# Two-layer graph neural network with edge messages, residuals and layer normalisation

A Trainium2 kernel in raw Bass, and a series of changes to it. Each change is traced through the code, then its result is given.

Each layer loops over passes of a 128-row node window and, inside a pass, over blocks of edges split into seven chunks. The tensor engine gathers node rows with one-hot matmuls and scatters messages into the PSUM accumulator `acc`. The vector, scalar and Pool engines build the one-hots and the messages, while SP issues most loads and keeps some layer-0 products in HBM for layer 1. Per-layer semaphores count blocks and chunks; many start at an offset of one ring, so that the first waits for a free slot succeed. Between the layers a node update, layer normalisation and a second high/low split prepare the table that layer 1 gathers from.

## The inputs

The reference program's inputs, by name, type and shape:

~~~text
x: float32 [3125, 16]
src: int32 [103125]
dst: int32 [103125]
edge_attr_16: float32 [103125, 16]
L0_gnn_W_tp: float32 [16, 16, 16]
L0_gnn_weight: float32 [16, 16]
L0_gnn_bias: float32 [16]
L1_gnn_kernel: float32 [16, 256]
L1_gnn_bias: float32 [256]
~~~

## The kernel

This version passes the check below. Parts that the changes do not touch are left out, as marked.

~~~python
import concourse.bass as bass
from concourse import mybir
from contextlib import ExitStack
def bass_gnn_resnorm_two_layers(
    nc: bass.Bass,
    x: bass.AP,
    src: bass.AP,
    dst: bass.AP,
    edge_T: bass.AP,
    tp_T: bass.AP,
    weight_T: bass.AP,
    bias0: bass.AP,
    kern: bass.AP,
    bias1: bass.AP,
    out: bass.AP,
):
    BF16 = mybir.dt.bfloat16
    F32, F16, I32, I16 = mybir.dt.float32, mybir.dt.float16, mybir.dt.int32, mybir.dt.int16
    U32 = mybir.dt.uint32
    ALU, ACT, AX = mybir.AluOpType, mybir.ActivationFunctionType, mybir.AxisListType
    ABSMAX = bass.bass_isa.ReduceOp.max
    N, C = x.shape
    E = src.shape[0]
    P = 125
    PF = 128
    T = 25
    BE = P * T
    NB = E // BE
    U = 3
    NJ = NB // U
    CHUNKS = [4, 4, 4, 4, 3, 3, 3]
    START = [sum(CHUNKS[:k]) for k in range(len(CHUNKS))]
    NK = len(CHUNKS)
    CM = max(CHUNKS)
    WIN = 128
    LO = 8
    HI = 392
    S = 32
    NP = HI * LO // S
    A = S // LO
    ACT_TILES = [[2, 1, 2, 1, 1, 1, 1], [2, 2, 2, 3, 2, 2, 2]]
    GATHER = [{1: range(T)}, {0: range(0, 13), 1: range(13, T)}]
    KEPT = [0, 1]
    POOL_SUMS = [6]
    DVE_SUMS = [k for k in range(NK) if k not in POOL_SUMS]
    POOL_ONE_HOTS = [5, 6]
    CR = U * NK
    assert NB * BE == E and NB % U == 0 and (U * NK) % 3 == 0 and NP * S == HI * LO >= N
    EW = BE * C // P
    R = 3 * C
    EXP, ONE = 0x7F800000, 1 << 23
    TOP = (127 + 14 + 127) * ONE
    X1S = float(2 ** 12)
    MSGX = 23
    dst16_d = nc.dram_tensor("dst16_scratch", [NB, BE], I16, kind="Internal").ap()
    w0_d = nc.dram_tensor("window_scratch", [2, NB], F32, kind="Internal").ap()
    xtab_d = [nc.dram_tensor(f"node_parts{l}", [NP * S + WIN, 2 * C], F16, kind="Internal").ap() for l in range(2)]
    nodes_d = nc.dram_tensor("nodes_kept", [NB, P, T * 2 * LO * 2 + 2 * T], F16, kind="Internal").ap()
    hoh_d = nc.dram_tensor("one_hots_kept", [NB, NK, P, HI], F16, kind="Internal").ap()
    ef_d = nc.dram_tensor("edge_parts", [R, E], BF16, kind="Internal").ap()
    ctx = ExitStack()
    with ctx:
        def sb(name, shape, dt):
            return ctx.enter_context(nc.sbuf_tensor(name, shape, dt))
        def sem(name):
            return ctx.enter_context(nc.semaphore(name))
# ... lines 67 to 83 left out
        NM = T * 2 * LO * 2
# ... lines 85 to 94 left out
        PROD, HALF = NK * CM * C * C, 3 * CM * C * C // 2
# ... lines 96 to 103 left out
        dstw = est[0:NB, :, :].rearrange("p u n -> p (u n)")
        dst32, dst16 = dstw[:, 0:2 * BE].bitcast(I32), dstw[:, 2 * BE:3 * BE].bitcast(I16)
        kst = sb("kst", [2 * R + 2, C * C], F16)
        kf = sb("kf", [2 * R + 2, C * C], F32)
        kh = sb("kh", [2 * R + 2, C * C], F16)
        kl = sb("kl", [2 * R + 2, C * C], F16)
        kw = sb("kw", [2 * R + 2, 2], F32)
        efr = sb("efr", [P, U, EW], F32)
        er1 = sb("er1", [P, EW], F32)
        er2 = sb("er2", [P, EW], F32)
        eparts = sb("eparts", [P, 3, EW], BF16)
        xn = sb("xn", [NP, S, C], F32)
        y = sb("y", [NP, S, C], F32)
        yd = sb("yd", [NP, S, C], F32)
        yq = sb("yq", [NP, S, C], F32)
        xpart = sb("xpart", [NP, S, 2, C], F16)
        st = sb("st", [NP, 4, S], F32)
        accs = sb("accs", [128, HI], F32)
        wtp = sb("wtp", [C, C, C], F32)
# ... lines 123 to 134 left out
        em = sb("em", [P, NB], F32)
        emx = sb("emx", [128, 2], F32)
        eme = sb("eme", [128, 1], I32)
        msc = sb("msc", [128, 2], I32)
        outs = sb("outs", [128, 1], F32)
        scf, invf, mscf = scl[:].bitcast(F32), inv[:].bitcast(F32), msc[:].bitcast(F32)
        ps = ctx.enter_context(nc.psum_tensor("ps", [128, 8, 512], F32))
        acc = ps[:, 0, 0:HI]
        G_SPLIT = 16
        s_in, s_dst, s_wts = sem("s_in"), sem("s_dst"), sem("s_wts")
        s_w0, s_wb, s_d16 = sem("s_w0"), sem("s_wb"), sem("s_d16")
        s_minmax, s_cast = sem("s_minmax"), sem("s_cast")
        s_pool = sem("s_pool")
        s_gp = sem("s_gp")
        s_mx, s_mxa, s_scale = sem("s_mx"), sem("s_mxa"), sem("s_scale")
        s_ready = sem("s_ready")
        s_ef, s_em, s_ema = sem("s_ef"), sem("s_em"), sem("s_ema")
        s_msc = sem("s_msc")
        s_xpart, s_xtab = sem("s_xpart"), sem("s_xtab")
        s_dv = sem("s_dv")
        s_wt, s_wrep = sem("s_wt"), sem("s_wrep")
        s_wblk = sem("s_wblk")
        s_acc0, s_accs = sem("s_acc0"), sem("s_accs")
        s_q, s_qd = sem("s_q"), sem("s_qd")
        s_var, s_std = sem("s_var"), sem("s_std")
        s_y, s_out = sem("s_y"), sem("s_out")
        s_sp_waits, s_pool_waits = sem("s_sp_waits"), sem("s_pool_waits")
        class Layer:
            def __init__(self, l):
                def slots(name):
                    return [sem(f"{name}{l}_{i}") for i in range(U)]
                self.l = l
                self.dst_in, self.src_in, self.edge_in = slots("dst_in"), slots("src_in"), slots("edge_in")
                self.win_in = slots("win_in")
                self.nodes_out, self.nodes_in = slots("nodes_out"), slots("nodes_in")
                self.kept_out = [sem(f"kept_out{l}_{k}") for k in range(NK)] if not l else None
                self.kept_in = [sem(f"kept_in{l}_{k}") for k in range(NK)] if l else None
                self.ef_in, self.ef_out = slots("ef_in"), slots("ef_out")
                self.zeroed = sem(f"zeroed{l}")
                self.rows_ready = sem(f"rows_ready{l}")
                self.woh_ready = sem(f"woh_ready{l}")
                self.lo_ready = sem(f"lo_ready{l}")
                self.hi_ready = sem(f"hi_ready{l}")
                self.e_high, self.e_mid = sem(f"e_high{l}"), sem(f"e_mid{l}")
                self.e_rest, self.e_split = sem(f"e_rest{l}"), sem(f"e_split{l}")
                self.e_max = sem(f"e_max{l}")
                self.mask_ready = sem(f"mask_ready{l}")
                self.gathered = sem(f"gathered{l}")
                self.g_copied = sem(f"g_copied{l}")
                self.abs_ready = sem(f"abs_ready{l}")
                self.hoh_act = sem(f"hoh_act{l}")
                self.hoh_pool = sem(f"hoh_pool{l}")
                self.v_ready = sem(f"v_ready{l}")
                self.scattered = sem(f"scattered{l}")
                self.b_ready = sem(f"b_ready{l}")
                self.prod_ready = sem(f"prod_ready{l}")
                self.half_ready = sem(f"half_ready{l}")
                self.quart_ready = sem(f"quart_ready{l}")
                self.eighth_ready = sem(f"eighth_ready{l}")
                self.msg_pool = sem(f"msg_pool{l}")
                self.msg_dve = sem(f"msg_dve{l}")
                self.mh_ready = sem(f"mh_ready{l}")
                self.ml_ready = sem(f"ml_ready{l}")
                self.moved = sem(f"moved{l}")
                self.acc_ready = sem(f"acc_ready{l}")
        L = [Layer(0), Layer(1)]
        def block_done(b):
            return b + (1 + U)
        def slot_free(b):
            return b + 1
        def chunk_done(q):
            return q + (1 + CR)
        def ring_free(q):
            return q + (1 + CR - NK)
        def banks_free(q):
            return q + (1 + CR - 3)
        def blocks_chunks_free(b):
            return b * NK + NK
        def among_done(n, k, some):
            return n * len(some) + (some.index(k) + 1 + len(some))
        def among_free(n, k, some):
            return n * len(some) + (some.index(k) + 1)
        def one_hot_done(n, k):
            return n * len(POOL_ONE_HOTS) + (POOL_ONE_HOTS.index(k) + 1 + U * len(POOL_ONE_HOTS))
        def passes(eng):
            return eng.value_load(npass[0:1, 0:1], min_val=1, max_val=(N + WIN - 1) // WIN)
# ... lines 221 to 226 left out
        def over_passes(eng, first, step):
            n = passes(eng)
            with eng.Fori(0, n) as r:
                first(r)
                each_block(eng, r, step)
        block = ctx.enter_context(nc.Block())
        @block.sync
        def _(sp):
            sp.dma_start(dst32, dst.rearrange("(b e) -> b e", b=NB)).then_inc(s_dst, 16)
            sp.wait_ge(s_pool, 1)
            sp.dma_start(xn[0:96, :, :], x[0:96 * S, :].rearrange("(p s) c -> p s c", s=S)).then_inc(s_in, 16)
            sp.dma_start(xn[96:97, :, :], x[96 * S:97 * S, :].rearrange("(p s) c -> p s c", s=S)).then_inc(s_in, 16)
            sp.dma_start(xn[97:98, 0:N - 97 * S, :], x[97 * S:N, :].rearrange("(p s) c -> p s c", p=1)).then_inc(s_in, 16)
            sp.dma_start(wtp[:], tp_T).then_inc(s_wts, 16)
            sp.dma_start(wtt[:], weight_T).then_inc(s_wts, 16)
            sp.dma_start(b0[:], bias0.rearrange("(p n) -> p n", p=1).broadcast_to([NP, C])).then_inc(s_wts, 16)
            for g in range(6):
                sp.dma_start(kf[g * C:(g + 1) * C, :], kern).then_inc(s_in, 16)
            for g in range(2):
                sp.dma_start(kf[2 * R + g:2 * R + g + 1, :], bias1.rearrange("(p n) -> p n", p=1)).then_inc(s_in, 16)
            sp.wait_ge(s_cast, 1)
            sp.dma_start(dst16_d, dst16).then_inc(s_d16, 16)
            sp.wait_ge(s_minmax, 1)
            sp.dma_start(w0_d.rearrange("k b -> b k"), w0s[:], allow_slow_non_contiguous=True).then_inc(s_w0, 16)
            sp.wait_ge(s_w0, 16)
            sp.dma_start(w0b[:].rearrange("p k b -> p (k b)"),
                         w0_d.rearrange("k b -> (k b)").rearrange("(o n) -> o n", o=1).broadcast_to([WIN, 2 * NB])
                         ).then_inc(s_wb, 16)
            sp.wait_ge(s_gp, 1)
            for l in range(2):
                sp.dma_start(xtab_d[l][NP * S:, :].rearrange("(p s) c -> p (s c)", s=16), zeros[0:WIN // 16, :]
                             ).then_inc(s_xtab, 16)
            sp.wait_ge(s_xpart, 1)
            sp.dma_start(xtab_d[0][0:NP * S, :].rearrange("(p s) c -> p (s c)", s=S),
                         xpart[:].rearrange("p s k c -> p (s k c)")).then_inc(s_xtab, 16)
            sp.wait_ge(s_d16, 16)
            sp.wait_ge(s_ready, 1)
            sp.wait_ge(s_xtab, 48)
            def load_dst(z, b, n, u, i):
                sp.wait_ge(z.woh_ready, slot_free(n))
                sp.sem_inc(s_sp_waits, 1)
                sp.dma_start(dstb[:, i, :], dst16_d[bass.ds(b, 1), :].broadcast_to([WIN, BE])
                             ).then_inc(z.dst_in[i], 16)
            def load_window(z, b, n, i):
                sp.wait_ge(z.gathered, slot_free(n))
                sp.sem_inc(s_sp_waits, 1)
                row = sp.value_load(wrow[z.l][0:1, bass.ds(b, 1)], min_val=0, max_val=NP * S)
                sp.dma_start(win[:, i, :], xtab_d[z.l][bass.ds(row, WIN), :]).then_inc(z.win_in[i], 16)
            def loads0(b, n, u, i):
                z = L[0]
                load_dst(z, b, n, u, i)
                sp.wait_ge(z.hi_ready, slot_free(n))
                sp.sem_inc(s_sp_waits, 1)
                sp.dma_start(srcr[:, i, :], src.rearrange("(b p t) -> b p t", b=NB, p=P)[bass.ds(b, 1), :, :]
                             .rearrange("o p t -> (o p) t")).then_inc(z.src_in[i], 16)
                sp.wait_ge(z.e_split, slot_free(n))
                sp.wait_ge(z.e_max, slot_free(n))
                sp.sem_inc(s_sp_waits, 1)
                sp.dma_start(efr[:, i, :], edge_T.rearrange("c e -> (c e)").rearrange("(b p n) -> b p n", b=NB, p=P)
                             [bass.ds(b, 1), :, :].rearrange("o p n -> (o p) n")).then_inc(z.ef_in[i], 16)
            def first0(r):
                sp.wait_ge(L[0].rows_ready, r * 2 + 2)
                sp.sem_inc(s_sp_waits, 1)
                for i in range(2):
                    loads0(i, r * NB + i, r * NJ, i)
                    load_window(L[0], i, r * NB + i, i)
            def step0(b, n, u, i, left):
                z = L[0]
                if left >= 2:
                    loads0(b + 2, n + 2, (u + 1 if i else u), (i + 2) % U)
                    load_window(z, b + 2, n + 2, (i + 2) % U)
                sp.wait_ge(z.mask_ready, block_done(n))
                sp.sem_inc(s_sp_waits, 1)
                sp.dma_start(nodes_d[bass.ds(b, 1), :, :].rearrange("o p n -> (o p) n"), nodes[:, i, :]
                             ).then_inc(z.nodes_out[i], 16)
                for k in range(NK):
                    sp.wait_ge(z.hoh_act, chunk_done(n * NK + k))
                    sp.sem_inc(s_sp_waits, 1)
                    sp.dma_start(hoh_d[bass.ds(b, 1), k, :, :].rearrange("o p n -> (o p) n"), hoh[:, k, 0, :]
                                 ).then_inc(z.kept_out[k], 16)
# ... lines 307 to 318 left out
            def loads1(b, n, u, i):
                load_dst(L[1], b, n, u, i)
                sp.wait_ge(L[1].b_ready, blocks_chunks_free(n))
                sp.sem_inc(s_sp_waits, 1)
                for g in range(2):
                    sp.dma_start(est[R * g:R * (g + 1), i, 0:BE], ef_d[:, bass.ds(b * BE, BE)]
                                 ).then_inc(L[1].edge_in[i], 16)
# ... lines 326 to 331 left out
            def first1(r):
                sp.wait_ge(L[1].rows_ready, r * 2 + 2)
                sp.sem_inc(s_sp_waits, 1)
                for i in range(2):
                    load_window(L[1], i, r * NB + i, i)
            def step1(b, n, u, i, left):
# ... lines 338 to 342 left out
                for k in range(NK):
                    sp.wait_ge(z.scattered, ring_free(n * NK + k))
                    sp.sem_inc(s_sp_waits, 1)
                    sp.dma_start(hoh[:, k, 0, :], hoh_d[bass.ds(b, 1), k, :, :].rearrange("o p n -> (o p) n")
                                 ).then_inc(z.kept_in[k], 16)
                load_nodes(ahead, n + 2, (i + 2) % U)
            sp.wait_ge(s_ef, 1)
            for i in range(2):
                loads1(i, i, 0, i)
                load_nodes(i, i, i)
            sp.wait_ge(s_xpart, 2)
            sp.dma_start(xtab_d[1][0:NP * S, :].rearrange("(p s) c -> p (s c)", s=S),
                         xpart[:].rearrange("p s k c -> p (s k c)")).then_inc(s_xtab, 16)
            sp.wait_ge(s_xtab, 64)
            over_passes(sp, first1, step1)
            cnt = passes(sp)
# ... lines 359 to 371 left out
        def _(pool):
# ... lines 373 to 410 left out
            def move(z, r):
# ... lines 412 to 417 left out
                nc.gpsimd.tensor_copy(wrow[z.l][:], wrowf[z.l][:]).then_inc(z.rows_ready, 1)
                pool.wait_ge(z.rows_ready, r * 2 + 4)
                pool.sem_inc(s_pool_waits, 1)
            def split_edges(z, b, n, u, i):
                pool.wait_ge(z.ef_in[i], u * 16 + 16)
                pool.sem_inc(s_pool_waits, 1)
                nc.gpsimd.tensor_copy(eparts[:, 0, :], efr[:, i, :]).then_inc(z.e_high, 1)
                pool.wait_ge(z.e_high, n + 1)
                pool.sem_inc(s_pool_waits, 1)
                nc.gpsimd.tensor_tensor(er1[:], efr[:, i, :], eparts[:, 0, :], ALU.subtract).then_inc(z.e_rest, 1)
                pool.wait_ge(z.e_rest, n + 1)
                pool.sem_inc(s_pool_waits, 1)
                nc.gpsimd.tensor_copy(eparts[:, 1, :], er1[:]).then_inc(z.e_mid, 1)
                pool.wait_ge(z.e_mid, n + 1)
                pool.sem_inc(s_pool_waits, 1)
                nc.gpsimd.tensor_tensor(eparts[:, 2, :], er1[:], eparts[:, 1, :], ALU.subtract).then_inc(z.e_split, 1)
                pool.wait_ge(z.e_split, block_done(n))
                pool.sem_inc(s_pool_waits, 1)
                nc.gpsimd.dma_start(
                    ef_d.rearrange("(k c) e -> k (c e)", k=3).rearrange("k (b p n) -> b p k n", b=NB, p=P)
                    [bass.ds(b, 1), :, :, :].rearrange("o p k n -> (o p) k n"), eparts[:]).then_inc(z.ef_out[i], 16)
            def one_hot(z, n, i, k):
                a, t = CHUNKS[k] - 1, START[k] + CHUNKS[k] - 1
                pool.wait_ge(z.hi_ready, block_done(n))
                pool.wait_ge(z.scattered, ring_free(n * NK + k))
                pool.sem_inc(s_pool_waits, 1)
                nc.gpsimd.tensor_scalar(hoh[:, k, a, :], iota_hi[:], hi8[:, i, t:t + 1], None, ALU.is_equal
                                        ).then_inc(z.hoh_pool, 1)
            def halves(q, k, c):
                z, m = L[1], CHUNKS[k]
                pool.wait_ge(z.prod_ready, chunk_done(q))
                pool.wait_ge(z.quart_ready, banks_free(q))
                pool.sem_inc(s_pool_waits, 1)
                nc.gpsimd.tensor_tensor(half[:, c, 0:m, :, :], prod[:, k, 0:m, :, 0:C // 2],
                                        prod[:, k, 0:m, :, C // 2:C], ALU.add).then_inc(z.half_ready, 1)
            def quarters(n, q, k, c):
                z, m = L[1], CHUNKS[k]
                pool.wait_ge(z.half_ready, chunk_done(q))
                if k in POOL_SUMS:
                    pool.wait_ge(z.eighth_ready, among_free(n, k, POOL_SUMS))
                else:
                    pool.wait_ge(z.msg_dve, among_free(n, k, DVE_SUMS))
                pool.sem_inc(s_pool_waits, 1)
                nc.gpsimd.tensor_tensor(quart[:, k, 0:m, :, :], half[:, c, 0:m, :, 0:C // 4],
                                        half[:, c, 0:m, :, C // 4:C // 2], ALU.add).then_inc(z.quart_ready, 1)
            def eighths(n, q, k):
                z, m = L[1], CHUNKS[k]
                pool.wait_ge(z.quart_ready, chunk_done(q))
                pool.wait_ge(z.msg_pool, among_done(n, k, POOL_SUMS) - 1)
                pool.sem_inc(s_pool_waits, 1)
                nc.gpsimd.tensor_tensor(eighth[:, 0:m, :, :], quart[:, k, 0:m, :, 0:2], quart[:, k, 0:m, :, 2:4],
                                        ALU.add).then_inc(z.eighth_ready, 1)
            def messages(n, q, k):
                z, m = L[1], CHUNKS[k]
                pool.wait_ge(z.eighth_ready, among_done(n, k, POOL_SUMS))
                pool.wait_ge(z.ml_ready, ring_free(q))
                pool.sem_inc(s_pool_waits, 1)
                nc.gpsimd.tensor_tensor(msg[:, k, 0:m, :], eighth[:, 0:m, :, 0], eighth[:, 0:m, :, 1],
                                        ALU.add).then_inc(z.msg_pool, 1)
            def lows(q, k, c):
                z = L[1]
                n = CHUNKS[k]
                pool.wait_ge(z.mh_ready, chunk_done(q))
                pool.wait_ge(z.v_ready, ring_free(q))
                pool.sem_inc(s_pool_waits, 1)
                nc.gpsimd.tensor_tensor(mpart[:, k, 0:n, 1, :], msg[:, k, 0:n, :], mpart[:, k, 0:n, 0, :],
                                        ALU.subtract).then_inc(z.ml_ready, 1)
            def layer(z):
                def step(b, n, u, i, left):
                    if not z.l:
                        split_edges(z, b, n, u, i)
                        for k in POOL_ONE_HOTS:
                            one_hot(z, n, i, k)
                    if z.l:
                        for k in range(NK):
                            q, c = n * NK + k, (i * NK + k) % 3
                            n3, k3 = n + (k + 3) // NK, (k + 3) % NK
                            if k + 3 < NK or left:
                                quarters(n3, q + 3, k3, c)
                            if k + 4 < NK or left:
                                halves(q + 4, (k + 4) % NK, (c + 1) % 3)
                            if k3 in POOL_SUMS and (k + 3 < NK or left):
                                eighths(n3, q + 3, k3)
                            if k + 2 < NK or left:
                                lows(q + 2, (k + 2) % NK, (c + 2) % 3)
                            if k3 in POOL_SUMS and (k + 3 < NK or left):
                                messages(n3, q + 3, k3)
                    else:
                        pool.wait_ge(z.ef_out[i], u * 16 + 16)
                        pool.sem_inc(s_pool_waits, 1)
                n = passes(pool)
                with pool.Fori(0, n) as r:
                    if z.l:
                        q = r * NB * NK
                        halves(q, 0, 0)
                        halves(q + 1, 1, 1)
                        for k in range(3):
                            if k:
                                halves(q + k + 1, k + 1, (k + 1) % 3)
                            quarters(r * NB, q + k, k, k)
                            if k in POOL_SUMS:
                                eighths(r * NB, q + k, k)
                                messages(r * NB, q + k, k)
                        lows(q, 0, 0)
                        lows(q + 1, 1, 1)
                    each_block(pool, r, step)
                    move(z, r)
            pool.wait_ge(s_wrep, 1)
            layer(L[0])
            pool.sem_inc(s_ef, 1)
            pool.wait_ge(s_em, 1)
            nc.gpsimd.partition_all_reduce(emx[:, 1:2], emx[:, 0:1], 128, ABSMAX).then_inc(s_ema, 1)
            layer(L[1])
        @block.scalar
        def _(act):
# ... lines 533 to 536 left out
            act.wait_ge(s_dst, 16)
            nc.scalar.copy(dst16, dst32).then_inc(s_cast, 1)
            act.wait_ge(s_wrep, 1)
            nc.scalar.copy(wrep[:], ps[:, 2, 0:C * C]).then_inc(s_wrep, 1)
            act.wait_ge(s_ready, 1)
            def copy_gathered(z, n, i):
                act.wait_ge(z.gathered, block_done(n))
                if z.l == 0:
                    act.wait_ge(z.v_ready, blocks_chunks_free(n))
                    nc.scalar.copy(gparts[:, i, :, :].rearrange("p t c -> p (t c)"),
                                   ps[0:P, 1:3, :].rearrange("p a n -> p (a n)")[:, 0:T * 2 * C]).then_inc(z.g_copied, 1)
                else:
                    act.wait_ge(z.prod_ready, blocks_chunks_free(n))
                    nc.scalar.activation(gsum[:, i, :, :], ps[0:P, 1, 0:T * C].rearrange("p (t c) -> p t c", t=T),
                                         ACT.Copy, scale=mscf[0:P, 0:1]).then_inc(z.g_copied, 1)
            def distances(z, n, u, q, k, i, c):
# ... lines 553 to 558 left out
                for a in range(ACT_TILES[z.l][k]):
                    t = START[k] + KEPT[z.l] + a
                    ins = nc.scalar.activation(habs[:, c, a, :], iota_hi[:], ACT.Abs, bias=hi8[:, i, t:t + 1],
                                               scale=-1.0)
                ins.then_inc(z.abs_ready, 1)
            def one_hots(z, n, q, k, c):
                m = ACT_TILES[z.l][k]
                act.wait_ge(z.abs_ready, q + 1)
                act.wait_ge(z.scattered, ring_free(q))
                if not z.l:
                    act.wait_ge(z.kept_out[k], n * 16 + 16)
                nc.scalar.activation(hoh[:, k, KEPT[z.l]:KEPT[z.l] + m, :], habs[:, c, 0:m, :], ACT.Relu, bias=1.0, scale=-1.0
                                     ).then_inc(z.hoh_act, 1)
            def highs(n, q, k):
                z, m = L[1], CHUNKS[k]
                if k in POOL_SUMS:
                    act.wait_ge(z.msg_pool, among_done(n, k, POOL_SUMS))
                else:
                    act.wait_ge(z.msg_dve, among_done(n, k, DVE_SUMS))
                act.wait_ge(z.v_ready, ring_free(q))
                nc.scalar.copy(mpart[:, k, 0:m, 0, :], msg[:, k, 0:m, :]).then_inc(z.mh_ready, 1)
            def layer(z):
                if z.l:
                    act.wait_ge(s_msc, 1)
                def first(r):
                    copy_gathered(z, r * NB, 0)
                    for k in range(2):
                        distances(z, r * NB, r * NJ, r * NB * NK + k, k, 0, k)
                    one_hots(z, r * NB, r * NB * NK, 0, 0)
                    if z.l:
                        for k in range(2):
                            highs(r * NB, r * NB * NK + k, k)
                def step(b, n, u, i, left):
                    for k in range(NK):
                        q, c = n * NK + k, (i * NK + k) % 3
                        if k + 2 < NK:
                            distances(z, n, u, q + 2, k + 2, i, (c + 2) % 3)
                        elif left:
                            distances(z, n + 1, (u + 1 if i == U - 1 else u), q + 2, k + 2 - NK, (i + 1) % U,
                                      (c + 2) % 3)
                        if k + 1 < NK or left:
                            one_hots(z, n + (k + 1) // NK, q + 1, (k + 1) % NK, (c + 1) % 3)
                        if z.l and (k + 2 < NK or left):
                            highs(n + (k + 2) // NK, q + 2, (k + 2) % NK)
                        if k == max(GATHER[z.l]) + (z.l == 0) and left:
                            copy_gathered(z, n + 1, (i + 1) % U)
                over_passes(act, first, step)
# ... lines 606 to 616 left out
        def _(dve):
# ... lines 618 to 626 left out
            def link(ins):
                chain[0] += 1
                ins.then_inc(s_dv, 1)
                dve.wait_ge(s_dv, chain[0])
# ... lines 631 to 647 left out
            def split(values, scale):
                link(nc.vector.tensor_scalar(yd[:], values[:], scale, None, ALU.mult))
                link(nc.vector.tensor_copy(xpart[:, :, 0, :], yd[:]))
                nc.vector.tensor_tensor(xpart[:, :, 1, :], yd[:], xpart[:, :, 0, :], ALU.subtract
                                        ).then_inc(s_xpart, 1)
# ... lines 653 to 675 left out
            def window_one_hot(z, b, n, u, i):
                dve.wait_ge(z.dst_in[i], u * 16 + 16)
                dve.wait_ge(z.gathered, slot_free(n))
                nc.vector.tensor_scalar(woh[:, i, 0:BE], dstb[:, i, :], wnode[z.l][:, bass.ds(b, 1)], None, ALU.is_equal
                                        ).then_inc(z.woh_ready, 1)
            def split_src(z, n, u, i):
                dve.wait_ge(z.src_in[i], u * 16 + 16)
                nc.vector.tensor_single_scalar(
                    lor[:, i, :, :], srcr[:, i, :].bitcast(I16)[:, 0:2 * T:2].unsqueeze(2).broadcast_to([P, T, 2]),
                    LO - 1, ALU.bitwise_and).then_inc(z.lo_ready, 1)
# ... lines 686 to 696 left out
            def largest_edge(z, b, n, u, i):
                dve.wait_ge(z.ef_in[i], u * 16 + 16)
                nc.vector.tensor_reduce(em[:, bass.ds(b, 1)], efr[:, i, :], AX.X, ALU.max, apply_absolute_value=True
                                        ).then_inc(z.e_max, 1)
# ... lines 701 to 713 left out
            def products(n, q, k, i, c):
                z = L[1]
                if k == 0:
                    dve.wait_ge(z.g_copied, block_done(n))
                dve.wait_ge(z.b_ready, chunk_done(q))
                dve.wait_ge(z.half_ready, ring_free(q))
                t, m = START[k], CHUNKS[k]
                nc.vector.tensor_tensor(
                    prod[:, k, 0:m, :, :],
                    ps[0:P, 2 + 2 * c:4 + 2 * c, :].rearrange("p a n -> p (a n)")[:, 0:m * C * C]
                    .rearrange("p (t i j) -> p t i j", t=m, i=C),
                    gsum[:, i, t:t + m, :].unsqueeze(2).broadcast_to([P, m, C, C]), ALU.mult).then_inc(z.prod_ready, 1)
            def messages(n, q, k):
                z, m = L[1], CHUNKS[k]
                dve.wait_ge(z.quart_ready, chunk_done(q))
                dve.wait_ge(z.ml_ready, ring_free(q))
                nc.vector.tensor_reduce(msg[:, k, 0:m, :], quart[:, k, 0:m, :, :], AX.X, ALU.add
                                        ).then_inc(z.msg_dve, 1)
            def layer(z):
                def step(b, n, u, i, left):
                    u1, i1 = (u + 1 if i == U - 1 else u), (i + 1) % U
                    for k in range(NK):
                        q, c = n * NK + k, (i * NK + k) % 3
                        if k == 5 and left >= 2:
                            window_one_hot(z, b + 2, n + 2, (u + 1 if i else u), (i + 2) % U)
                        if k == 3 and left and not z.l:
                            split_src(z, n + 1, u1, i1)
                        if k == 5 and not z.l:
                            largest_edge(z, b, n, u, i)
                        if k == 0:
                            if z.l:
                                dve.wait_ge(z.nodes_in[i], u * 16 + 16)
                            else:
                                dve.wait_ge(z.mask_ready, block_done(n))
                                dve.wait_ge(z.g_copied, block_done(n))
                        if z.l:
                            if k + 4 < NK:
                                products(n, q + 4, k + 4, i, (c + 1) % 3)
                            elif left:
                                products(n + 1, q + 4, k + 4 - NK, i1, (c + 1) % 3)
                            one_hots(z, q, k, i, c)
                            if (k + 2) % NK in DVE_SUMS and (k + 2 < NK or left):
                                messages(n + (k + 2) // NK, q + 2, (k + 2) % NK)
                            dve.wait_ge(z.ml_ready, chunk_done(q))
                            spread(z, k, i, c, mpart[:, k, 0:CHUNKS[k], :, :].rearrange("p t g c -> p t (g c)"))
                        else:
                            one_hots(z, q, k, i, c)
                            if k == 3 and left:
                                masks(z, n + 1, u1, i1)
                            t = START[k]
                            spread(z, k, i, c, gparts[:, i, t:t + CHUNKS[k], :])
                def first(r):
                    n = r * NB
                    window_one_hot(z, 0, n, r * NJ, 0)
                    window_one_hot(z, 1, n + 1, r * NJ, 1)
                    if not z.l:
                        split_src(z, n, r * NJ, 0)
                        masks(z, n, r * NJ, 0)
                    if z.l:
                        for k in range(4):
                            products(n, n * NK + k, k, 0, k % 3)
                        for k in range(2):
                            if k in DVE_SUMS:
                                messages(n, n * NK + k, k)
                cnt = passes(dve)
                with dve.Fori(0, cnt) as r:
                    first(r)
                    each_block(dve, r, step)
                    nc.vector.tensor_scalar(wnode[z.l][:], wnode[z.l][:], float(WIN), None, ALU.add).then_inc(z.moved, 1)
                    dve.wait_ge(z.moved, r + 1)
            def layer_norm(res, which):
                link(nc.vector.tensor_reduce(st[:, 0, :], y[:], AX.X, ALU.add))
                link(nc.vector.tensor_scalar(st[:, 0, :], st[:, 0, :], 1.0 / C, None, ALU.mult))
                link(nc.vector.tensor_tensor(yd[:], y[:], st[:, 0, :].unsqueeze(2).broadcast_to([NP, S, C]), ALU.subtract))
                link(nc.vector.tensor_tensor(yq[:], yd[:], yd[:], ALU.mult))
                link(nc.vector.tensor_reduce(st[:, 1, :], yq[:], AX.X, ALU.add))
                nc.vector.tensor_scalar(st[:, 1, :], st[:, 1, :], 1.0 / C, 1e-5, ALU.mult, ALU.add).then_inc(s_var, 1)
                dve.wait_ge(s_std, which)
                link(nc.vector.reciprocal(st[:, 3, :], st[:, 2, :]))
                return nc.vector.tensor_tensor(res[:], yd[:], st[:, 3, :].unsqueeze(2).broadcast_to([NP, S, C]), ALU.mult)
            dve.wait_ge(s_d16, 16)
            link(nc.vector.memset(est[0:2 * R, :, BE:], 0.0))
            layer(L[0])
            dve.wait_ge(L[0].e_max, U + 1)
            link(nc.vector.tensor_reduce(emx[0:P, 0:1], em[:], AX.X, ALU.max))
            nc.vector.tensor_scalar(emx[:, 0:1], emx[:, 0:1], 1.0, None, ALU.max).then_inc(s_em, 1)
            for a in range(A):
                dve.wait_ge(s_q, a + 1)
                for h in range(4):
                    ins = nc.vector.tensor_tensor(
                        tq[:, 2 * h:2 * h + 2, :, :],
                        ps[0:NP, 2 + h, :].rearrange("p (l u o) -> p l u o", l=2, u=C),
                        xn[:, a * LO + 2 * h:a * LO + 2 * h + 2, :].unsqueeze(3).broadcast_to([NP, 2, C, C]), ALU.mult)
                ins.then_inc(s_qd, 1)
                dve.wait_ge(s_qd, a + 1)
                link(nc.vector.tensor_reduce(yq[:, a * LO:(a + 1) * LO, :], tq.rearrange("p l u o -> p l o u"), AX.X, ALU.add))
            link(nc.vector.tensor_tensor(y[:], xn[:], yq[:], ALU.add))
            link(nc.vector.tensor_tensor(y[:], y[:], b0[:].unsqueeze(1).broadcast_to([NP, S, C]), ALU.add))
            link(layer_norm(xn, 1))
            dve.wait_ge(s_xtab, 48)
            split(xn, X1S)
            dve.wait_ge(s_ema, 1)
            link(nc.vector.tensor_single_scalar(eme[:], emx[:, 1:2].bitcast(I32), EXP, ALU.bitwise_and))
            nc.vector.tensor_scalar(msc[:, 1:2], eme[:], float(MSGX * ONE), None, ALU.add)
# ... lines 818 to 820 left out
            link(nc.vector.tensor_scalar(outs[:], outs[:], 1.0 / X1S, None, ALU.mult))
            layer(L[1])
            for a in range(A):
                dve.wait_ge(s_q, A + a + 1)
                link(nc.vector.tensor_tensor(y[:, a * LO:(a + 1) * LO, :], xn[:, a * LO:(a + 1) * LO, :],
                                             ps[0:NP, 2 + a, 0:128].rearrange("p (l c) -> p l c", l=LO), ALU.add))
            layer_norm(y, 2).then_inc(s_y, 1)
        @block.tensor
        def _(pe):
            for z in L:
                pe.sem_inc(z.gathered, U)
                pe.sem_inc(z.scattered, CR)
                pe.sem_inc(z.b_ready, CR)
            pe.wait_ge(s_wt, 1)
            for u in range(C):
                ins = nc.tensor.matmul(ps[:, 2, u * C:(u + 1) * C], wtr[:, u, :, :].rearrange("w l v -> w (l v)"),
                                       wtt[:], start=True, stop=True)
            ins.then_inc(s_wrep, 1)
            pe.wait_ge(s_ready, 1)
            def gather(z, n, u, i, tiles=range(T)):
                if tiles[0] == 0:
                    pe.wait_ge(z.woh_ready, block_done(n))
                    pe.wait_ge(z.win_in[i], u * 16 + 16)
                    pe.wait_ge(z.g_copied, n + U)
                for t in tiles:
                    edges = woh[:, i, t * P:t * P + PF]
                    if z.l == 0:
                        bank, at = (1, t) if t < G_SPLIT else (2, t - G_SPLIT)
                        ins = nc.tensor.matmul(ps[:, bank, at * 2 * C:(at + 1) * 2 * C], edges, win[:, i, :],
                                               start=True, stop=True)
                    else:
                        for g in range(2):
                            ins = nc.tensor.matmul(ps[:, 1, t * C:(t + 1) * C], edges, win[:, i, g * C:(g + 1) * C],
                                                   start=(g == 0), stop=(g == 1))
                if tiles[-1] == T - 1:
                    ins.then_inc(z.gathered, 1)
            def edge_matrices(z, n, u, q, k, i, c):
                if k == 0:
                    pe.wait_ge(z.edge_in[i], u * 32 + 32)
                pe.wait_ge(z.prod_ready, banks_free(q))
                for a in range(CHUNKS[k]):
                    t = START[k] + a
                    ins = nc.tensor.matmul(ps[:, 2 + 2 * c + a // 2, (a % 2) * C * C:(a % 2 + 1) * C * C],
                                           est[:, i, t * P:t * P + PF], kst[:], start=True, stop=True)
                ins.then_inc(z.b_ready, 1)
            def scatter(z, n, q, k):
                pe.wait_ge(z.v_ready, chunk_done(q))
                pe.wait_ge(z.hoh_act, chunk_done(q))
                if z.l:
                    pe.wait_ge(z.kept_in[k], n * 16 + 16)
                elif k in POOL_ONE_HOTS:
                    pe.wait_ge(z.hoh_pool, one_hot_done(n, k))
                for a in range(CHUNKS[k]):
                    for g in range(2):
                        ins = nc.tensor.matmul(acc, vst[:, k, a, g, :], hoh[:, k, a, :], start=False, stop=False,
                                               skip_group_check=True)
                ins.then_inc(z.scattered, 1)
            def layer(z):
                nc.tensor.matmul(acc, zeros[:, 0:128], zeros[:, 0:HI], start=True, stop=False, skip_group_check=True)
                def first(r):
                    gather(z, r * NB, r * NJ, 0)
                    if z.l:
                        for k in range(5):
                            edge_matrices(z, r * NB, r * NJ, r * NB * NK + k, k, 0, k % 3)
                def step(b, n, u, i, left):
                    u1 = u + 1 if i == U - 1 else u
                    for k in range(NK):
                        q, c = n * NK + k, (i * NK + k) % 3
                        if z.l:
                            if k + 5 < NK:
                                edge_matrices(z, n, u, q + 5, k + 5, i, (c + 2) % 3)
                            elif left:
                                edge_matrices(z, n + 1, u1, q + 5, k + 5 - NK, (i + 1) % U, (c + 2) % 3)
                        if k in GATHER[z.l] and left:
                            gather(z, n + 1, u1, (i + 1) % U, GATHER[z.l][k])
                        scatter(z, n, q, k)
                over_passes(pe, first, step)
                nc.tensor.matmul(acc, zeros[:, 0:128], zeros[:, 0:HI], start=False, stop=True, skip_group_check=True
                                 ).then_inc(z.acc_ready, 1)
            layer(L[0])
            pe.wait_ge(s_accs, 1)
            pe.wait_ge(s_wblk, 1)
            for a in range(A):
                if a:
                    pe.wait_ge(s_qd, a)
                for h in range(4):
                    ins = nc.tensor.matmul(ps[0:NP, 2 + h, :], accs[:, a:HI:A],
                                           wblk.rearrange("p l n -> p (l n)")[:, h * 512:(h + 1) * 512],
                                           start=True, stop=True)
                ins.then_inc(s_q, 1)
            pe.wait_ge(s_qd, A)
            layer(L[1])
            pe.wait_ge(s_accs, 2)
            for a in range(A):
                nc.tensor.transpose(ps[0:NP, 2 + a, 0:128], accs[:, a:HI:A], ident[:]).then_inc(s_q, 1)
def kernel(x, src, dst, edge_attr_16, L0_gnn_W_tp, L0_gnn_weight, L0_gnn_bias, L1_gnn_kernel, L1_gnn_bias):
    import numpy as _np
# ... lines 918 to 934 left out
    for name, a in laid.items():
        a = _np.ascontiguousarray(a)
        arrays[f"in_{name}_dram"] = a
        args.append(nc.dram_tensor(f"in_{name}_dram", a.shape, _mybir.dt.from_np(a.dtype), kind="ExternalInput").ap())
    args.append(nc.dram_tensor("out_0_dram", (3125, 16), _mybir.dt.float32, kind="ExternalOutput").ap())
# ... lines 940 to 943 left out
~~~

## The check

Each version is built for the chip and then run in the instruction-level simulator with its race detector on. The run must end, and the outputs must be finite and agree with the reference within bounds. A version can fail by a data race (a PSUM bank conflict among them), a semaphore race, a deadlock, NaN or inf, wrong values, a read of memory that it has not written, or a refusal by the build. The simulator fills memory that was never written with NaN and refuses most reads of bytes that still belong to an earlier tile.

## Change 1, to the kernel above

~~~diff
--- before.py
+++ after.py
@@ -38,10 +38,10 @@
     S = 32
     NP = HI * LO // S
     A = S // LO
-    ACT_TILES = [[2, 1, 2, 1, 1, 1, 1], [2, 2, 2, 3, 2, 2, 2]]
+    ACT_TILES = [[2, 1, 2, 1, 1, 1, 1], [3, 2, 2, 2, 2, 2, 2]]
     GATHER = [{1: range(T)}, {0: range(0, 13), 1: range(13, T)}]
     KEPT = [0, 1]
-    POOL_SUMS = [6]
+    POOL_SUMS = [5]
     DVE_SUMS = [k for k in range(NK) if k not in POOL_SUMS]
     POOL_ONE_HOTS = [5, 6]
     CR = U * NK
~~~

The change moves the third layer-1 `ACT_TILES` tile from chunk 3 to chunk 0, and the Pool-summed chunk from 6 to 5. Two things are to be checked: whether the counts on `eighth_ready`, `msg_pool` and `msg_dve` match the order in which chunks are summed, and whether the kept tile, the scalar engine and the vector engine together write each layer-1 tile of `hoh` once before `scatter`.

`POOL_SUMS` keeps length 1 and `DVE_SUMS` keeps length 6, now 0, 1, 2, 3, 4, 6. Pool's step at k = 2 calls `eighths` and `messages` for chunk 5. In block n, `eighths` waits for `msg_pool` n + 1, the starting 1 plus n earlier messages. `messages` waits for `eighth_ready` n + 2, and `highs` for `msg_pool` n + 2. DVE sums chunks 0 and 1 in advance, then 2, 3, 4, skips 5, and sums 6 at k = 4. Chunk 6 has index 5, so `among_done(n, 6, DVE_SUMS)` is 6n + 12: the starting 6 plus 6n + 6 sums. The counts follow the order of the sums, and chunks 5 and 6 both have 3 tiles.

In layer 1 the kept load fills tile 0 and `KEPT[1]` starts the scalar engine at tile 1. Chunk 0 gets tiles 1 to 3 from it, which completes four. Chunk 3 gets 1 and 2, leaving tile 3 for DVE, the split that four-tile chunks 1 and 2 already have. The largest entry stays 3 for `habs`. `scatter` waits on `v_ready`, `hoh_act` and `kept_in[k]`, so each tile is written once and first.

Verdict: it passes the check.

Result: the version passed the check.

## Change 2, to the kernel above

~~~diff
--- before.py
+++ after.py
@@ -505,6 +505,15 @@
                     else:
                         pool.wait_ge(z.ef_out[i], u * 16 + 16)
                         pool.sem_inc(s_pool_waits, 1)
+                pool.sem_inc(z.e_split, U)
+                pool.sem_inc(z.rows_ready, 2)
+                pool.sem_inc(z.hoh_pool, U * len(POOL_ONE_HOTS))
+                pool.sem_inc(z.half_ready, CR)
+                pool.sem_inc(z.quart_ready, CR)
+                pool.sem_inc(z.ml_ready, CR)
+                if POOL_SUMS:
+                    pool.sem_inc(z.eighth_ready, len(POOL_SUMS))
+                    pool.sem_inc(z.msg_pool, len(POOL_SUMS))
                 n = passes(pool)
                 with pool.Fori(0, n) as r:
                     if z.l:
~~~

The change adds `sem_inc` calls at the start of the Pool `layer`, raising eight of the layer's semaphores before its loop. Two things are to be checked: whether each one's total starting count equals the offset in `block_done`, `chunk_done`, `among_done` or `one_hot_done`, or in the `rows_ready` waits, and whether the `ef_d` transfer in `split_edges` starts only after its block's last `eparts` write.

`block_done(0)` is 0 + 1 + 3 = 4. In the kernel above, Pool's wait for `e_split` 4 in block 0 comes after a single increment, the one on the last subtract. That kernel passes, so three counts stand before it. `pool.sem_inc(z.e_split, U)` in `layer` adds three more, making 6 against an offset of 3.

The last subtract writes `eparts[:, 2, :]`, and the `ef_d` transfer reads all of `eparts[:]`. Planes 0 and 1 are covered by the waits on `e_high` and `e_mid` at n + 1. For plane 2 in block 0, `pool.wait_ge(z.e_split, block_done(n))` finds 6 before the subtract has finished and lets the transfer start. The Trainium skill's GPSIMD page says completion gates what waits on the instruction's semaphore and does not hold back the next Pool instruction, so no wait here orders the transfer's read of plane 2 behind that write.

`hoh_pool` is also oversupplied: `scatter` of chunk 5 needs `one_hot_done(0, 5)` = 7 and already has 12. That is likely met later, since Pool calls `split_edges` before `one_hot`, and chunks 0 to 4 scatter first. The unordered access to `eparts` in block 0 is a data race.

Verdict: it fails with a data race.

Result: the version failed with a data race.

~~~text
RaceCondition: Single-core race (core 0)
READ(eparts) without proper synchronization with prior op WRITE(eparts) which is Pool instruction #27, but this READ is only synchronized with Pool instructions through #26. The current op is SDMA packets on SWDGE queue 0 (qPoolDynamic) engines 0,1,2,3,4 (#0 on engine 0).
Prior Instruction I-1488 :  PL TensorTensor out=[dt.bfloat16@eparts_set+800:[[1200, 125], [1, 400]]] in=[dt.float32@er1_set:[[400, 125], [1, 400]], dt.bfloat16@eparts_set+400:[[1200, 125], [1, 400]]] op=AluOpType.subtract  update:S[e_split0]++1
[cut]
~~~

## Change 3, to the kernel above

~~~diff
--- before.py
+++ after.py
@@ -827,10 +827,6 @@
             layer_norm(y, 2).then_inc(s_y, 1)
         @block.tensor
         def _(pe):
-            for z in L:
-                pe.sem_inc(z.gathered, U)
-                pe.sem_inc(z.scattered, CR)
-                pe.sem_inc(z.b_ready, CR)
             pe.wait_ge(s_wt, 1)
             for u in range(C):
                 ins = nc.tensor.matmul(ps[:, 2, u * C:(u + 1) * C], wtr[:, u, :, :].rearrange("w l v -> w (l v)"),
@@ -876,6 +872,9 @@
                                                skip_group_check=True)
                 ins.then_inc(z.scattered, 1)
             def layer(z):
+                pe.sem_inc(z.gathered, U)
+                pe.sem_inc(z.scattered, CR)
+                pe.sem_inc(z.b_ready, CR)
                 nc.tensor.matmul(acc, zeros[:, 0:128], zeros[:, 0:HI], start=True, stop=False, skip_group_check=True)
                 def first(r):
                     gather(z, r * NB, r * NJ, 0)
~~~

The change moves the starting increments of `gathered`, `scattered` and `b_ready` from the top of the tensor engine's block into its `layer`, once per layer. Two things are to be checked: whether the tensor engine can reach `layer(L[1])` while other engines, such as SP in `loads1`, wait on those `L[1]` counts, and whether `s_wt` and `s_ready` can be raised before the `L[0]` counts are.

PE reaches `layer(L[1])` after layer 0, `s_accs` 1, `s_wblk` 1 and `s_qd` 4. DVE raises `s_qd` in the node loop, before its own second `split` and `layer(L[1])`. SP in `loads1` waits for `L[1].b_ready` at `blocks_chunks_free`, 7 and then 14. In the kernel above, SP's next step after those loads is `sp.wait_ge(s_xpart, 2)`, which needs that second `split` and so PE's whole node update. Thus nothing SP does past that wait feeds the node update, and the loads only fill layer-1 inputs. PE therefore arrives even if SP is held, adds `CR` = 21 to `b_ready`, and releases both waits.

For `L[0]`, SP and ACT wait on `s_ready` before their loops. DVE's `window_one_hot` waits on `dst_in` first, and Pool's `split_edges` on `ef_in`, both filled by SP after `s_ready`. No engine is held on an `L[0]` count before `s_ready`, so the set-up that raises `s_wt` and `s_ready` runs without them. Each layer adds `U`, `CR` and `CR` once, before its first matmul, so every later wait sees the same totals.

Verdict: it passes the check.

Result: the version passed the check.
